# A change to a kernel

A Trainium2 kernel in raw Bass. Each change is traced through the code before it is run; then its result is given, and at the end why.

## The inputs

From the reference program:

~~~python
kernel_name = 'mk_dlrm_tower_d1_rec_r8_7016a3'
~~~

The reference program's inputs, by name, type and shape:

~~~text
dense_ctx: float32 [1024, 16]
ids: int32 [1024, 39]
tbl_0: float32 [1250, 16]
tbl_1: float32 [1000, 16]
tbl_2: float32 [12500, 16]
tbl_3: float32 [1250, 16]
tbl_4: float32 [125000, 16]
tbl_5: float32 [12500, 16]
tbl_6: float32 [1250, 16]
tbl_7: float32 [1250, 16]
tbl_8: float32 [1250, 16]
tbl_9: float32 [1250, 16]
tbl_10: float32 [1000, 16]
tbl_11: float32 [1250, 16]
tbl_12: float32 [1000, 16]
tbl_13: float32 [125000, 16]
tbl_14: float32 [1000, 16]
tbl_15: float32 [125000, 16]
tbl_16: float32 [1250, 16]
tbl_17: float32 [1250, 16]
tbl_18: float32 [12500, 16]
tbl_19: float32 [125000, 16]
tbl_20: float32 [12500, 16]
tbl_21: float32 [12500, 16]
tbl_22: float32 [1250, 16]
tbl_23: float32 [1000, 16]
tbl_24: float32 [1250, 16]
tbl_25: float32 [1000, 16]
tbl_26: float32 [1250, 16]
tbl_27: float32 [125000, 16]
tbl_28: float32 [12500, 16]
tbl_29: float32 [1000, 16]
tbl_30: float32 [1000, 16]
tbl_31: float32 [1000, 16]
tbl_32: float32 [12500, 16]
tbl_33: float32 [1250, 16]
tbl_34: float32 [1250, 16]
tbl_35: float32 [125000, 16]
tbl_36: float32 [125000, 16]
tbl_37: float32 [1250, 16]
tbl_38: float32 [1000, 16]
W_top1: float32 [272, 512]
b_top1: float32 [512]
W_top2: float32 [512, 256]
b_top2: float32 [256]
W_top3: float32 [256, 1]
L0_rec_w0: float32 [39, 39, 128]
L0_rec_w1: float32 [39, 64, 128]
L0_rec_w2: float32 [39, 64, 128]
L0_rec_b0: float32 [128]
L0_rec_b1: float32 [128]
L0_rec_b2: float32 [128]
~~~

## The kernel

This version passes the check below.

~~~python
from contextlib import ExitStack
import concourse.bass as bass
from concourse import mybir
F32 = mybir.dt.float32
F32R = mybir.dt.float32r
I32 = mybir.dt.int32
ALU = mybir.AluOpType
ACT = mybir.ActivationFunctionType
AX_X = mybir.AxisListType.X
P = 128
FIELDS = 39
DIM = 16
BATCH = 1024
SIZE = 128
HALF = SIZE // 2
TILE = 512
SAMPLES = TILE // DIM
TILES = BATCH // SAMPLES
GROUPS = P // FIELDS
SLOTS = -(-FIELDS * SAMPLES // P)
FULL = FIELDS * SAMPLES // SLOTS
ROTATIONS = FIELDS // 2 + 1
C0 = -(-ROTATIONS // GROUPS)
C0_ROWS = [P] * C0
FRONT = FIELDS - C0
BACK = slice(GROUPS * FRONT, P)
BACK_ROWS = P - GROUPS * FRONT
AGAIN = -(-(FRONT + BACK_ROWS - FIELDS) * SAMPLES // SLOTS)
assert BACK_ROWS >= C0 - 1 + ROTATIONS and C0 * GROUPS >= ROTATIONS
C1 = -(-FIELDS // 2)
C1_ROWS = [P] * C1
QUARTER = P // 4
UNIT = 4
NATIVE, OWN, POOL, STACKED = range(4)
UNITS = {
    "0a": (OWN, 0, 3), "0b": (NATIVE, 3, C0),
    "1a": (NATIVE, 12, 16), "1b": (POOL, 0, 4), "1c": (OWN, 8, 12), "1d": (POOL, 4, 8),
    "1e": (NATIVE, 16, C1 - 1), "1s": (STACKED, C1 - 1, C1),
    "2a": (NATIVE, 12, 16), "2b": (POOL, 0, 4), "2c": (NATIVE, 8, 12), "2d": (POOL, 4, 8),
    "2e": (NATIVE, 16, C1 - 1), "2s": (STACKED, C1 - 1, C1),
}
SPLIT = [3, 12, 8]
SPREAD = {
    "p": (0, [[j, 4 + j, 8 + j, 12 + j] for j in range(4)]),
    "q": (4, [[16 + j, 20 + j, 24 + j, 28 + j] for j in range(4)]),
    "r": (8, [[32, 34, 36, 35], [33, 38, 37, 37]]),
}
SPREAD_CHUNKS = 10
READS = {
    "a": [("p", j, False) for j in range(4)], "b": [("q", j, False) for j in range(4)],
    "c": [("p", j, True) for j in range(4)], "d": [("q", j, True) for j in range(4)],
    "e": [("r", 0, False), ("r", 1, False), ("r", 0, True), ("r", 1, True)],
}
START, END = "start", "end"
FORMED = (["0a", "0b", "1a", "1b", "1c", "1d", "1e"],
          ["0a", "0b", "2b", "2a", "2c", "2d", "1a", "1b", "2e", "1c", "1d", "1e"],
          ["2b", "2a", "2d", "2c", "2e"])
HIGHS = (["0a", "1b", "1c", "1d", "1s"],
         ["0a", "2b", "2d", "1b", "2s", "1c", "1d", "1s"],
         ["2b", "2d", "2s"])
OWN_LOWS = (["0a", "1c", "1s"],
            ["0a", "2s", "1c", "1s"],
            ["2s"])
POOL_LOWS = (["1b", "1d"],
             ["2b", "2d", "1b", "1d"],
             ["2b", "2d"])
TAKEN = (["0b", "0a", "1a", "1b", "1c", "1e", "1d", "1s"],
         ["0b", "0a", "2a", "2c", "2b", "1a", "2d", "2e", "2s", "1b", "1c", "1e", "1d", "1s"],
         ["2a", "2c", "2b", "2d", "2e", "2s"])
RING = 4
POOL_RING = 2
def count(steps, t, unit=None, kinds=range(4), ago=0):
    start, turn, end = steps
    def of_kinds(units):
        return sum(UNITS[u][0] in kinds for u in units)
    def upto(units):
        return of_kinds(units[:units.index(unit) + 1]) if unit else 0
    if t is START:
        return upto(start)
    if t is END:
        return of_kinds(start) + of_kinds(turn) * (TILES - 1 - ago) + upto(turn if ago else end)
    return of_kinds(start) + upto(turn) - of_kinds(turn) * ago + t * of_kinds(turn)
def slot(t, unit):
    return (count(FORMED, t if t is START or t is END else 0, unit) - 1) % RING
assert len(FORMED[1]) % RING == 0
assert [UNITS[u][0] for u in FORMED[0][1 - RING:]] == [UNITS[u][0] for u in FORMED[1][1 - RING:]]
H1 = 512
H2 = 256
CTX = 16
TOP_LOADS = 11
WRITES = 3
M1 = H1 // P
M2 = H2 // P
BANK = 512
NH = BATCH // BANK
Z_COLS = (slice(0, BANK), slice(BANK, BATCH - SAMPLES), slice(BATCH - SAMPLES, BATCH))
def tower(nc, table, ids, offsets, ctx_t, w0a, w0b, w1, w2, b0, b1, b2, wt1, bt1, wt2, bt2, wt3, out):
    with ExitStack() as ctx:
        def sb(name, shape, dt=F32):
            return ctx.enter_context(nc.sbuf_tensor(name, shape, dt))
        def sem(name):
            return ctx.enter_context(nc.semaphore(name))
        x0_dram = nc.dram_tensor("x0_rows", [1 + TILES * 2 * FIELDS, TILE], F32, kind="Internal").ap()
        ids_sb = sb("ids_sb", [P, TILES * SLOTS], I32)
        offsets_sb = sb("offsets_sb", [P, SLOTS], I32)
        rows_sb = sb("rows_sb", [P, 2, SLOTS], I32)
        gathered = sb("gathered", [P, 2, SLOTS * DIM])
        x0_rep = sb("x0_rep", [P, TILE])
        prod = sb("prod", [P, RING, UNIT, TILE])
        own_hi = sb("own_hi", [P, UNIT, TILE], F32R)
        own_lo = sb("own_lo", [P, UNIT, TILE], F32R)
        pool_hi = sb("pool_hi", [P, POOL_RING, UNIT, TILE], F32R)
        pool_lo = sb("pool_lo", [P, POOL_RING, UNIT, TILE], F32R)
        stacked = sb("stacked", [P, TILE], F32R)
        direct01 = sb("direct01", [P, TILE])
        direct2 = sb("direct2", [P, TILE])
        w0_sb = sb("w0_sb", [P, C0, SIZE])
        w1_sb = sb("w1_sb", [P, C1 - 1 - SPLIT[1], SIZE])
        w2_sb = sb("w2_sb", [P, C1 - 1 - SPLIT[2], SIZE])
        w0_hi = sb("w0_hi", [P, SPLIT[0], SIZE], F32R)
        w0_lo = sb("w0_lo", [P, SPLIT[0], SIZE], F32R)
        w1_hi = sb("w1_hi", [P, SPLIT[1], SIZE], F32R)
        w1_lo = sb("w1_lo", [P, SPLIT[1], SIZE], F32R)
        w2_hi = sb("w2_hi", [P, SPLIT[2], SIZE], F32R)
        w2_lo = sb("w2_lo", [P, SPLIT[2], SIZE], F32R)
        ws_hi = sb("ws_hi", [P, 2, SIZE], F32R)
        ws_lo = sb("ws_lo", [HALF, 2, SIZE], F32R)
        b0_sb = sb("b0_sb", [P, 1])
        b1_sb = sb("b1_sb", [P, 1])
        b2_sb = sb("b2_sb", [P, 1])
        z = sb("z", [P, 2, BATCH])
        wt1_sb = sb("wt1_sb", [P, 2, H1])
        wt1c_sb = sb("wt1c_sb", [3 * CTX, H1])
        wt2_sb = sb("wt2_sb", [P, M1, H2])
        wt3_sb = sb("wt3_sb", [P, M2])
        bt1_sb = sb("bt1_sb", [P, M1])
        bt2_sb = sb("bt2_sb", [P, M2])
        def staged(slot, rows, chunks):
            return prod[0:rows, slot, :, :].rearrange("p u n -> p (u n)")[:, 0:chunks * SIZE].rearrange(
                "p (c s) -> p c s", s=SIZE)
        w1_staged, w2_staged, w0b_staged = staged(0, P, SPLIT[1]), staged(1, P, SPLIT[2]), staged(2, P, C0)
        ws_staged = staged(3, P, 2)
        with ExitStack() as passing:
            x0_rot = passing.enter_context(
                nc.sbuf_tensor("x0_rot", [P, C0, TILE], F32))
            x0_spread = passing.enter_context(
                nc.sbuf_tensor("x0_spread", [P, 2, SPREAD_CHUNKS, TILE], F32))
        z_hi = sb("z_hi", [P, 2, BATCH], F32R)
        ctx_parts = sb("ctx_parts", [3 * CTX, BATCH], F32R)
        wt1c_parts = sb("wt1c_parts", [3 * CTX, H1], F32R)
        h1_hi0 = sb("h1_hi0", [P, M1, BANK], F32R)
        h1 = sb("h1", [P, M1, BANK])
        ctx_sb = sb("ctx_sb", [3 * CTX, BATCH])
        h1_lo0 = sb("h1_lo0", [P, M1, BANK], F32R)
        h1_hi1 = sb("h1_hi1", [P, M1, BANK], F32R)
        h1_lo1 = sb("h1_lo1", [P, M1, BANK], F32R)
        h1_hi, h1_lo = (h1_hi0, h1_hi1), (h1_lo0, h1_lo1)
        own_hi_flat = own_hi[:, :, :].rearrange("p u n -> p (u n)")
        wt1_hi = own_hi_flat[:, 0:2 * H1].rearrange("p (c n) -> p c n", c=2)
        wt1_lo = own_hi_flat[:, 2 * H1:4 * H1].rearrange("p (c n) -> p c n", c=2)
        z_lo = own_lo[:, :, :].rearrange("p u n -> p (u n)").rearrange("p (c n) -> p c n", c=2)
        wt2_hi, wt2_lo = (x[:, 0, :, :].rearrange("p u n -> p (u n)")[:, 0:M1 * H2].rearrange(
            "p (c n) -> p c n", c=M1) for x in (pool_hi, pool_lo))
        wt1c_hi = x0_rep[0:3 * CTX, :].bitcast(F32R)
        h2 = prod[:, 1, :, :].rearrange("p (m h) n -> p m h n", h=NH)
        y = prod[0:1, 0, 0:NH, :]
        ps = ctx.enter_context(nc.psum_tensor("ps", [P, 8, BANK], F32))
        ps0, ps1, ps2 = (ps[:, i, :] for i in range(3))
        rep_ps = ps[:, 3, :]
        x1 = (ps[:, 4, :], ps[:, 6, :])
        x2 = (ps[:, 5, :], ps[:, 7, :])
        stacked_ps = ps[0:HALF, 7, :]
        BANKS1 = ((6, 0, 3, 4), (0, 1, 5, 2))
        BANKS2 = ((6, 7), (3, 4))
        BANKS3 = (6, 3)
        ids_loaded = sem("ids_loaded")
        rows_ready = sem("rows_ready")
        rows_seen = sem("rows_seen")
        tile_gathered = [sem("tile_gathered_" + half) for half in ("even", "odd")]
        x0_written = [sem("x0_written_" + half) for half in ("even", "odd")]
        rep_loaded = sem("rep_loaded")
        rep_ready = sem("rep_ready")
        rows_in_hbm = sem("rows_in_hbm")
        rot_loaded = {unit: sem("rot_loaded_" + unit) for unit in ("0a", "0b")}
        spread_loaded = {(letter, half): sem("spread_loaded_" + letter + ("_even", "_odd")[half])
                         for letter in SPREAD for half in range(2)}
        w0_loaded = sem("w0_loaded")
        w0b_loaded = sem("w0b_loaded")
        w0_ready = sem("w0_ready")
        w1_loaded = sem("w1_loaded")
        w2_loaded = sem("w2_loaded")
        ws_loaded = sem("ws_loaded")
        whi_ready = sem("whi_ready")
        wlo_ready = sem("wlo_ready")
        biases_loaded = sem("biases_loaded")
        top_loaded = sem("top_loaded")
        prod_ready = sem("prod_ready")
        half_ready = sem("half_ready")
        hi_ready = sem("hi_ready")
        stacked_hi_ready = sem("stacked_hi_ready")
        own_lo_ready = sem("own_lo_ready")
        pool_lo_ready = sem("pool_lo_ready")
        used = {NATIVE: sem("native_used"), OWN: sem("own_used"), POOL: sem("pool_used"),
                STACKED: sem("stacked_used")}
        x1_ready = sem("x1_ready")
        x1_swapped = sem("x1_swapped")
        x2_ready = sem("x2_ready")
        x2_swapped = sem("x2_swapped")
        direct0_ready = sem("direct0_ready")
        direct1_ready = sem("direct1_ready")
        direct2_ready = sem("direct2_ready")
        sum01_done = sem("sum01_done")
        sum2_done = sem("sum2_done")
        z_hi_ready = sem("z_hi_ready")
        z_lo_ready = sem("z_lo_ready")
        top_hi_ready = sem("top_hi_ready")
        top_lo_ready = sem("top_lo_ready")
        h1_done = sem("h1_done")
        h1_hi_ready = sem("h1_hi_ready")
        h1_lo_ready = sem("h1_lo_ready")
        h2_done = sem("h2_done")
        h2_ready = sem("h2_ready")
        y_done = sem("y_done")
        y_ready = sem("y_ready")
        out_written = sem("out_written")
        def x0_rows(t, first, pattern):
            return bass.AP(tensor=x0_dram.tensor, offset=t * (2 * FIELDS * TILE) + (TILE + first), ap=pattern)
        block = ctx.enter_context(nc.Block())
        @block.gpsimd
        def _(pool):
            def low_parts(t, unit):
                _, first, end = UNITS[unit]
                i = POOL_LOWS[0 if t is START else 1].index(unit) % POOL_RING
                pool.wait_ge(hi_ready, count(HIGHS, t, unit, (OWN, POOL)))
                nc.gpsimd.tensor_tensor(pool_lo[:, i, 0:end - first, :], prod[:, slot(t, unit), 0:end - first, :],
                                        pool_hi[:, i, 0:end - first, :].bitcast(F32), ALU.subtract
                                        ).then_inc(pool_lo_ready, 1)
            def look_up(tile, half):
                nc.gpsimd.tensor_tensor(rows_sb[:, half, :], ids_sb[:, bass.ds(tile * SLOTS, SLOTS)], offsets_sb[:],
                                        ALU.add).then_inc(rows_ready, 1)
            def gather(tile, half, first, end):
                if first == 0:
                    pool.wait_ge(rows_ready, tile + 1)
                    pool.sem_inc(rows_seen, 1)
                for j in range(first, end):
                    nc.gpsimd.indirect_dma_start(
                        gathered[:, half, DIM * j:DIM * (j + 1)], None, table[:, :],
                        bass.IndirectOffsetOnAxis(ap=rows_sb[:, half, j:j + 1], axis=0),
                    ).then_inc(tile_gathered[half], 16)
            def rows_free(tile, half):
                pool.wait_ge(x0_written[half], 8 * WRITES * (tile - half))
            EARLY, MIDWAY = 7, 9
            pool.wait_ge(ids_loaded, 32)
            for tile in range(2):
                look_up(tile, tile)
                gather(tile, tile, 0, SLOTS)
            rows_free(2, 0)
            look_up(2, 0)
            low_parts(START, "1b")
            gather(2, 0, 0, SLOTS)
            rows_free(3, 1)
            look_up(3, 1)
            low_parts(START, "1d")
            gather(3, 1, 0, EARLY)
            def turn(t, half):
                low_parts(t, "2b")
                gather(t + 3, 1 - half, EARLY, MIDWAY)
                low_parts(t, "2d")
                low_parts(t, "1b")
                gather(t + 3, 1 - half, MIDWAY, SLOTS)
                rows_free(t + 4, half)
                look_up(t + 4, half)
                low_parts(t, "1d")
                gather(t + 4, half, 0, EARLY)
            with pool.Fori(0, TILES - 5, 2) as t:
                for half in range(2):
                    turn(t + half, half)
            with pool.Fori(TILES - 4, TILES - 3) as t:
                low_parts(t, "2b")
                gather(t + 3, 1, EARLY, MIDWAY)
                low_parts(t, "2d")
                low_parts(t, "1b")
                gather(t + 3, 1, MIDWAY, SLOTS)
                low_parts(t, "1d")
            with pool.Fori(TILES - 3, TILES - 1) as t:
                for unit in POOL_LOWS[1]:
                    low_parts(t, unit)
            for unit in POOL_LOWS[2]:
                low_parts(END, unit)
        @block.sync
        def _(sp):
            sp.dma_start(ids_sb[:], ids).then_inc(ids_loaded, 16)
            sp.dma_start(offsets_sb[:], offsets).then_inc(ids_loaded, 16)
            sp.dma_start(w0_sb[:], w0a).then_inc(w0_loaded, 16)
            sp.dma_start(w0b_staged, w0b).then_inc(w0b_loaded, 16)
            for i, w, w_staged, w_sb, loaded in ((1, w1, w1_staged, w1_sb, w1_loaded),
                                                 (2, w2, w2_staged, w2_sb, w2_loaded)):
                whole = w[0:(C1 - 1) * P, :].rearrange("(c p) s -> p c s", p=P)
                sp.dma_start(w_staged, whole[:, 0:SPLIT[i], :]).then_inc(loaded, 16)
                sp.dma_start(w_sb[:, :, :], whole[:, SPLIT[i]:, :]).then_inc(loaded, 16)
                for g in range(2):
                    sp.dma_start(ws_staged[HALF * g:HALF * (g + 1), i - 1, :], w[(C1 - 1) * P:, :]
                                 ).then_inc(ws_loaded, 16)
            for b, b_sb in ((b0, b0_sb), (b1, b1_sb), (b2, b2_sb)):
                sp.dma_start(b_sb[:], b.rearrange("(s a) -> s a", a=1)).then_inc(biases_loaded, 16)
            def write_x0(tile, half):
                sp.wait_ge(tile_gathered[half], 8 * SLOTS * (tile - half + 2))
                n = SLOTS * DIM
                sp.dma_start(x0_rows(tile, 0, [[n, AGAIN], [FIELDS * TILE, 2], [1, n]]),
                             gathered[0:AGAIN, half, :].unsqueeze(1).to_broadcast([AGAIN, 2, n])
                             ).then_inc(x0_written[half], 16)
                sp.dma_start(x0_rows(tile, AGAIN * n, [[n, FULL - AGAIN], [1, n]]), gathered[AGAIN:FULL, half, :]
                             ).then_inc(x0_written[half], 16)
                rest = FIELDS * TILE - FULL * n
                sp.dma_start(x0_rows(tile, FULL * n, [[rest, 1], [1, rest]]), gathered[FULL:FULL + 1, half, 0:rest]
                             ).then_inc(x0_written[half], 16)
            def load_rotations(t):
                sp.dma_start(x0_rep[0:BACK.start, :], x0_rows(t, 0, [[TILE, FRONT], [0, GROUPS], [1, TILE]])
                             ).then_inc(rep_loaded, 16)
                sp.dma_start(x0_rep[BACK, :], x0_rows(t, FRONT * TILE, [[TILE, BACK_ROWS], [1, TILE]])
                             ).then_inc(rep_loaded, 16)
                for unit in ("0a", "0b"):
                    _, c, end = UNITS[unit]
                    n = (end - c) * TILE
                    sp.dma_start(x0_rot[0:BACK.start, c:end, :],
                                 x0_rows(t, c * TILE, [[TILE, FRONT], [C0 * TILE, GROUPS], [1, n]])
                                 ).then_inc(rot_loaded[unit], 16)
                    sp.dma_start(x0_rot[BACK, c:end, :], x0_rows(t, (FRONT + c) * TILE, [[0, BACK_ROWS], [1, n]])
                                 ).then_inc(rot_loaded[unit], 16)
            def load_spread(t, letter, half):
                first, fields = SPREAD[letter]
                for quarter in range(4):
                    rows = slice(QUARTER * quarter, QUARTER * (quarter + 1))
                    field, step = fields[0][quarter], fields[1][quarter] - fields[0][quarter]
                    sp.dma_start(x0_spread[rows, half, first:first + len(fields), :],
                                 x0_rows(t, field * TILE, [[0, QUARTER], [step * TILE, len(fields)], [1, TILE]])
                                 ).then_inc(spread_loaded[letter, half], 16)
            def reload_spread(t, letter, half):
                last_unit = {"p": "2c", "q": "2d", "r": "2e"}[letter]
                sp.wait_ge(prod_ready, count(FORMED, t, last_unit))
                load_spread(t + 2, letter, half)
            def reload_rotations(tile, half, turn):
                sp.wait_ge(x0_written[half], 8 * WRITES * (tile - half + 2))
                sp.sem_inc(rows_in_hbm, 1)
                sp.wait_ge(prod_ready, count(FORMED, turn, "0b"))
                load_rotations(tile)
            write_x0(0, 0)
            sp.wait_ge(x0_written[0], 16 * WRITES)
            load_rotations(0)
            for letter in SPREAD:
                load_spread(0, letter, 0)
            write_x0(1, 1)
            for i in range(3):
                sp.dma_start(wt1c_sb[CTX * i:CTX * (i + 1)], wt1[2 * P:, :]).then_inc(top_loaded, 16)
            for dst, src in ((wt1_sb[:], wt1[0:2 * P, :].rearrange("(c p) n -> p c n", p=P)),
                             (wt2_sb[:], wt2.rearrange("(c p) n -> p c n", p=P)),
                             (wt3_sb[:], wt3), (bt1_sb[:], bt1), (bt2_sb[:], bt2)):
                sp.dma_start(dst, src).then_inc(top_loaded, 16)
            reload_rotations(1, 1, START)
            sp.wait_ge(x0_written[1], 16 * WRITES)
            for letter in SPREAD:
                load_spread(1, letter, 1)
            write_x0(2, 0)
            def reload(t, half, write=True):
                reload_rotations(t + 2, half, t)
                for letter in SPREAD:
                    reload_spread(t, letter, half)
                if write:
                    write_x0(t + 3, 1 - half)
            with sp.Fori(0, TILES - 5, 2) as t:
                reload(t, 0)
                reload(t + 1, 1)
            reload(TILES - 4, 0)
            reload(TILES - 3, 1, write=False)
            sp.wait_ge(prod_ready, count(FORMED, TILES - 2, "2e"))
            for i in range(3):
                sp.dma_start(ctx_sb[CTX * i:CTX * (i + 1)], ctx_t).then_inc(top_loaded, 16)
            sp.wait_ge(y_ready, NH)
            sp.dma_start(out.rearrange("(h b) a -> a h b", h=NH), y).then_inc(out_written, 16)
            sp.wait_ge(out_written, 16)
        @block.vector
        def _(dve):
            dve.sem_inc(sum01_done, 1)
            dve.sem_inc(sum2_done, 1)
            dve.wait_ge(w0_loaded, 16)
            dve.wait_ge(w0b_loaded, 16)
            nc.vector.tensor_tensor(w0_sb[:], w0_sb[:], w0b_staged, ALU.add).then_inc(w0_ready, 1)
            for i, (w, w_hi, w_lo) in enumerate(((w0_sb[:, 0:SPLIT[0], :], w0_hi, w0_lo),
                                                 (w1_staged, w1_hi, w1_lo), (w2_staged, w2_hi, w2_lo),
                                                 (ws_staged[0:HALF], ws_hi[0:HALF], ws_lo))):
                dve.wait_ge(whi_ready, i + 1)
                nc.vector.tensor_tensor(w_lo[:], w, w_hi[:].bitcast(F32), ALU.subtract).then_inc(wlo_ready, 1)
            dve.wait_ge(wlo_ready, 4)
            def products(t, unit, chunk_rows, left, right, half=None):
                units = FORMED[0] if t is START else FORMED[1] + FORMED[2 if t is END else 1]
                place = len(units) - 1 - units[::-1].index(unit) - RING
                if place >= 0:
                    holder = units[place]
                    ago = int(t is not START and place < len(FORMED[1]))
                    if UNITS[holder][0] == NATIVE:
                        dve.wait_ge(used[NATIVE], count(TAKEN, t, holder, [NATIVE], ago))
                    elif UNITS[holder][0] == OWN:
                        dve.wait_ge(own_lo_ready, count(OWN_LOWS, t, holder, ago=ago))
                    else:
                        dve.wait_ge(pool_lo_ready, count(POOL_LOWS, t, holder, ago=ago))
                    if holder[1] == "e":
                        dve.wait_ge(own_lo_ready, count(OWN_LOWS, t, holder[0] + "s", ago=ago))
                _, first, end = UNITS[unit]
                end += unit[1] == "e"
                full = sum(chunk_rows[c] == chunk_rows[0] for c in range(first, end))
                parts = ((first, full), (first + full, end - first - full))
                if unit[1] == "e":
                    parts = ((first, UNIT // 2), (first + UNIT // 2, UNIT // 2))
                if half is not None:
                    parts = ((first + half * UNIT // 2, UNIT // 2),)
                for c, m in parts:
                    if m:
                        rows = chunk_rows[c]
                        last = nc.vector.tensor_tensor(prod[0:rows, slot(t, unit), c - first:c - first + m, :],
                                                       left(rows, c, m), right(rows, c, m), ALU.mult)
                last.then_inc(half_ready if half == 0 else prod_ready, 1)
            def low_parts(t, unit, rows=P):
                _, first, end = UNITS[unit]
                dve.wait_ge(hi_ready, count(HIGHS, t, unit, (OWN, POOL)))
                nc.vector.tensor_tensor(own_lo[0:rows, 0:end - first, :], prod[0:rows, slot(t, unit), 0:end - first, :],
                                        own_hi[0:rows, 0:end - first, :].bitcast(F32), ALU.subtract
                                        ).then_inc(own_lo_ready, 1)
            def stacked_low_parts(t, unit=None):
                i = slot(t, unit[0] + "e") if unit else slot(START, "1e")
                dve.wait_ge(stacked_hi_ready, 2 * count(HIGHS, t, unit, (STACKED,)))
                nc.vector.tensor_tensor(stacked[HALF:P, :], prod[0:HALF, i, UNIT - 1, :],
                                        stacked_ps, ALU.subtract).then_inc(own_lo_ready, 1)
            def same(x):
                return lambda rows, c, m: x[0:rows, :].unsqueeze(1).to_broadcast([rows, m, TILE])
            def chunks_of(x):
                return lambda rows, c, m: x[0:rows, c:c + m, :]
            def layer0(t, tile):
                dve.wait_ge(rep_ready, tile + 1)
                for unit in ("0a", "0b"):
                    dve.wait_ge(rot_loaded[unit], 32 * (tile + 1))
                    products(t, unit, C0_ROWS, chunks_of(x0_rot), same(rep_ps))
                    if unit == "0a" and t is not START:
                        stacked_low_parts(t)
                low_parts(t, "0a")
            def form(t, tile, place, unit, x, half=None):
                reads = READS[unit[1]]
                first = UNITS[unit][1]
                letter, _, swapped = reads[0]
                if x is x1 and not swapped:
                    dve.wait_ge(spread_loaded[letter, place], 32 * (tile - place + 2))
                def spread(rows, c, m):
                    c = SPREAD[letter][0] + reads[c - first][1]
                    return x0_spread[0:rows, place, c:c + m, :]
                def factor(rows, c, m):
                    return same(x[reads[c - first][2]])(rows, c, m)
                products(t, unit, C1_ROWS, spread, factor, half)
            def form_first(t, tile, place):
                form(t, tile, place, "2a", x2, half=0)
                form(t, tile, place, "2b", x2)
                form(t, tile, place, "2a", x2, half=1)
            def sum_dims(z_out, src):
                return nc.vector.tensor_reduce(z_out, src.rearrange("p (b d) -> p b d", d=DIM), AX_X, ALU.add)
            def sum01(t):
                dve.wait_ge(direct0_ready, t + 1)
                dve.wait_ge(direct1_ready, t + 1)
                sum_dims(z[:, 0, bass.ds(t * SAMPLES, SAMPLES)], direct01[:, :]).then_inc(sum01_done, 1)
            def sum2(t):
                dve.wait_ge(direct2_ready, t + 2)
                sum_dims(z[:, 1, bass.ds(t * SAMPLES, SAMPLES)], direct2[:, :]).then_inc(sum2_done, 1)
            layer0(START, 0)
            dve.wait_ge(x1_ready, 2)
            for unit in ("1a", "1b", "1c", "1d"):
                if unit == "1c":
                    dve.wait_ge(x1_swapped, 4)
                form(START, 0, 0, unit, x1)
            low_parts(START, "1c")
            form(START, 0, 0, "1e", x1)
            dve.wait_ge(pool_lo_ready, 1)
            def turn(t, half):
                layer0(t, t + 1)
                dve.wait_ge(x2_ready, 2 * (t + 1))
                form_first(t, t, half)
                dve.wait_ge(x2_swapped, 4 * (t + 1))
                form(t, t, half, "2c", x2)
                form(t, t, half, "2d", x2)
                sum01(t)
                dve.wait_ge(x1_ready, 2 * (t + 2))
                form(t, t + 1, 1 - half, "1a", x1)
                form(t, t + 1, 1 - half, "1b", x1)
                form(t, t, half, "2e", x2)
                dve.wait_ge(x1_swapped, 4 * (t + 2))
                form(t, t + 1, 1 - half, "1c", x1)
                stacked_low_parts(t, "2s")
                form(t, t + 1, 1 - half, "1d", x1)
                low_parts(t, "1c")
                form(t, t + 1, 1 - half, "1e", x1)
                sum2(t)
            with dve.Fori(0, TILES - 2, 2) as t:
                turn(t, 0)
                turn(t + 1, 1)
            with dve.Fori(TILES - 2, TILES - 1) as t:
                turn(t, 0)
            last = TILES - 1
            stacked_low_parts(END)
            def low(dst, src, hi):
                return nc.vector.tensor_tensor(dst, src, hi.bitcast(F32), ALU.subtract)
            def z_low_parts(i):
                cols = Z_COLS[i]
                dve.wait_ge(z_hi_ready, i + 1)
                low(z_lo[:, :, cols], z[:, :, cols], z_hi[:, :, cols]).then_inc(z_lo_ready, 1)
            dve.wait_ge(top_hi_ready, 1)
            low(wt1c_parts[0:2 * CTX, :], wt1c_sb[0:2 * CTX, :], wt1c_hi[0:2 * CTX, :]).then_inc(top_lo_ready, 1)
            dve.wait_ge(top_hi_ready, 2)
            rows = slice(2 * CTX, 3 * CTX)
            low(ctx_parts[rows, :], ctx_sb[rows, :], ctx_parts[rows, :]).then_inc(top_lo_ready, 1)
            dve.wait_ge(top_hi_ready, 5)
            low(wt1_lo, wt1_sb[:], wt1_hi).then_inc(top_lo_ready, 1)
            z_low_parts(0)
            dve.wait_ge(x2_ready, 2 * TILES)
            form_first(END, last, 1)
            dve.wait_ge(x2_swapped, 4 * TILES)
            for unit in ("2d", "2c", "2e"):
                form(END, last, 1, unit, x2)
            stacked_low_parts(END, "2s")
            sum01(last)
            def h1_low_parts(n):
                for m in range(M1):
                    dve.wait_ge(h1_hi_ready, 2 * (M1 * n + m + 1))
                    low(h1_lo[n][:, m, :], h1[:, m, :], h1_hi[n][:, m, :]).then_inc(h1_lo_ready, 1)
            h1_low_parts(0)
            dve.wait_ge(top_hi_ready, 6)
            low(wt2_lo, wt2_sb[:], wt2_hi).then_inc(top_lo_ready, 1)
            z_low_parts(1)
            sum2(last)
            z_low_parts(2)
            h1_low_parts(1)
            for n in range(NH):
                dve.wait_ge(y_done, n + 1)
                nc.vector.tensor_copy(y[:, n, :], ps[0:1, BANKS3[n], :]).then_inc(y_ready, 1)
        @block.tensor
        def _(pe):
            LAYERS = ((C0_ROWS, w0_sb, 0, w0_hi, w0_lo, ps0),
                      (C1_ROWS, w1_sb, SPLIT[1], w1_hi, w1_lo, ps1),
                      (C1_ROWS, w2_sb, SPLIT[2], w2_hi, w2_lo, ps2))
            def contract(t, unit):
                layer = int(unit[0])
                chunk_rows, w_native, native_first, w_hi, w_lo, out_ps = LAYERS[layer]
                of_layer = [u for u in TAKEN[0 if t is START else 2 if t is END else 1] if u[0] == unit[0]]
                start, stop = unit == of_layer[0], unit == of_layer[-1]
                kind, first, end = UNITS[unit]
                if unit == "2a":
                    pe.wait_ge(half_ready, TILES if t is END else t + 1)
                elif kind == NATIVE:
                    pe.wait_ge(prod_ready, count(FORMED, t, unit))
                elif kind == POOL:
                    pe.wait_ge(pool_lo_ready, count(POOL_LOWS, t, unit))
                else:
                    pe.wait_ge(own_lo_ready, count(OWN_LOWS, t, unit))
                if kind == STACKED:
                    nc.tensor.matmul(out_ps, ws_hi[:, layer - 1, :], stacked[:, :], start=start, stop=False)
                    mm = nc.tensor.matmul(out_ps, ws_lo[:, layer - 1, :], stacked[0:HALF, :], start=False, stop=stop)
                    mm.then_inc(used[STACKED], 1)
                    return
                i = (count(POOL_LOWS, t if t is START or t is END else 0, unit) - 1) % POOL_RING if kind == POOL else 0
                for c in range(first, end):
                    rows = slice(0, chunk_rows[c])
                    begin, finish = start and c == first, stop and c == end - 1
                    if unit == "2a" and c == first + UNIT // 2:
                        pe.wait_ge(prod_ready, count(FORMED, t, unit))
                    if kind == NATIVE:
                        mm = nc.tensor.matmul(out_ps, w_native[rows, c - native_first, :],
                                              prod[rows, slot(t, unit), c - first, :], start=begin, stop=finish)
                    else:
                        hi, lo = ((own_hi[rows, c - first, :], own_lo[rows, c - first, :]) if kind == OWN else
                                  (pool_hi[rows, i, c - first, :], pool_lo[rows, i, c - first, :]))
                        nc.tensor.matmul(out_ps, w_hi[rows, c, :], lo, start=begin, stop=False)
                        nc.tensor.matmul(out_ps, w_lo[rows, c, :], hi, start=False, stop=False)
                        mm = nc.tensor.matmul(out_ps, w_hi[rows, c, :], hi, start=False, stop=finish)
                mm.then_inc(used[kind], 1)
            pe.wait_ge(w0_ready, 1)
            pe.wait_ge(wlo_ready, 4)
            pe.wait_ge(w1_loaded, 32)
            pe.wait_ge(w2_loaded, 32)
            def keep_busy(n):
                for _ in range(n):
                    nc.tensor.matmul(ps2, w0_sb[:, 0, :], w0_sb[:, 0:TILE // SIZE, :].rearrange(
                        "p c s -> p (c s)"), start=True, stop=True)
            pe.wait_ge(x0_written[0], 16 * WRITES)
            keep_busy(9)
            for unit in TAKEN[0]:
                if unit == "1a":
                    keep_busy(4)
                elif unit == "1b":
                    keep_busy(5)
                contract(START, unit)
            with pe.Fori(0, TILES - 1) as t:
                for unit in TAKEN[1]:
                    if unit == "0b":
                        pe.wait_ge(direct0_ready, t + 1)
                    elif unit == "2a":
                        pe.wait_ge(direct2_ready, t + 1)
                    elif unit == "1a":
                        pe.wait_ge(direct1_ready, t + 1)
                    contract(t, unit)
            def mlp1(n):
                cols = slice(BANK * n, BANK * (n + 1))
                for m in range(M1):
                    outs = slice(P * m, P * (m + 1))
                    bank = ps[:, BANKS1[n][m], :]
                    for c in range(2):
                        nc.tensor.matmul(bank, wt1_hi[:, c, outs], z_lo[:, c, cols], start=(c == 0), stop=False)
                        nc.tensor.matmul(bank, wt1_lo[:, c, outs], z_hi[:, c, cols], start=False, stop=False)
                        nc.tensor.matmul(bank, wt1_hi[:, c, outs], z_hi[:, c, cols], start=False, stop=False)
                    nc.tensor.matmul(bank, wt1c_parts[:, outs], ctx_parts[:, cols],
                                     start=False, stop=True).then_inc(h1_done, 1)
            def mlp2(n):
                for m in range(M2):
                    outs = slice(P * m, P * (m + 1))
                    bank = ps[:, BANKS2[n][m], :]
                    for c in range(M1):
                        pe.wait_ge(h1_lo_ready, M1 * n + (M1 if n == 0 else c + 1))
                        nc.tensor.matmul(bank, wt2_hi[:, c, outs], h1_lo[n][:, c, :], start=(c == 0), stop=False)
                        nc.tensor.matmul(bank, wt2_lo[:, c, outs], h1_hi[n][:, c, :], start=False, stop=False)
                        mm = nc.tensor.matmul(bank, wt2_hi[:, c, outs], h1_hi[n][:, c, :],
                                              start=False, stop=(c == M1 - 1))
                    mm.then_inc(h2_done, 1)
            def mlp3(n):
                for c in range(M2):
                    pe.wait_ge(h2_ready, M2 * n + c + 1)
                    mm = nc.tensor.matmul(ps[0:1, BANKS3[n], :], wt3_sb[:, c:c + 1], h2[:, c, n, :],
                                          start=(c == 0), stop=(c == M2 - 1))
                mm.then_inc(y_done, 1)
            pe.wait_ge(z_lo_ready, 1)
            pe.wait_ge(top_lo_ready, 3)
            pe.wait_ge(top_hi_ready, 5)
            mlp1(0)
            pe.wait_ge(direct2_ready, TILES)
            for unit in TAKEN[2]:
                contract(END, unit)
            pe.wait_ge(top_lo_ready, 4)
            mlp2(0)
            pe.wait_ge(z_lo_ready, 3)
            mlp1(1)
            mlp3(0)
            mlp2(1)
            mlp3(1)
        @block.scalar
        def _(act):
            def relu(dst, src, bias):
                return nc.scalar.activation(dst, src, ACT.Relu, bias=bias)
            def copy(dst, src):
                return nc.scalar.activation(dst, src, ACT.Copy)
            LOW, HIGH = slice(0, HALF), slice(HALF, SIZE)
            def high_parts(t, unit, rows=P):
                kind, first, end = UNITS[unit]
                formed = unit[0] + "e" if kind == STACKED else unit
                act.wait_ge(prod_ready, count(FORMED, t, formed))
                ring = POOL_RING if kind == POOL else 1
                n = count(TAKEN, t if t is START or t is END else 0, unit, [kind])
                if n > ring:
                    act.wait_ge(used[kind], count(TAKEN, t, unit, [kind]) - ring)
                if kind == STACKED:
                    src = prod[:, slot(t, formed), UNIT - 1, :]
                    for dst in (stacked_ps.bitcast(F32R), stacked[0:HALF, :]):
                        copy(dst, src[0:HALF, :]).then_inc(stacked_hi_ready, 1)
                    return
                hi = own_hi if kind == OWN else pool_hi[:, (n - 1) % POOL_RING, :, :]
                dst, src = hi[0:rows, 0:end - first, :], prod[0:rows, slot(t, unit), 0:end - first, :]
                copy(dst, src).then_inc(hi_ready, 1)
            def copy_rep(tile):
                act.wait_ge(rep_loaded, 32 * (tile + 1))
                copy(rep_ps, x0_rep[:, :]).then_inc(rep_ready, 1)
            def next_factor(out_ps, bias, x, x_ready):
                for half in (LOW, HIGH):
                    relu(x[0][half, :], out_ps[LOW, :], bias[LOW, :]).then_inc(x_ready, 1)
            def swapped_factor(out_ps, bias, x, x_swapped):
                for quarter in range(4):
                    dst = slice(QUARTER * quarter, QUARTER * (quarter + 1))
                    src = slice(QUARTER, HALF) if quarter % 2 == 0 else slice(0, QUARTER)
                    relu(x[1][dst, :], out_ps[src, :], bias[src, :]).then_inc(x_swapped, 1)
            def direct_outputs(tile, out_ps, bias, direct, direct_ready):
                act.wait_ge(sum01_done, tile + 1)
                relu(direct, out_ps[HIGH, :], bias[HIGH, :]).then_inc(direct_ready, 1)
            def factor1(t):
                act.wait_ge(used[OWN], count(TAKEN, t, "0a", [OWN]))
                next_factor(ps0, b0_sb, x1, x1_ready)
            def factor1_swapped():
                swapped_factor(ps0, b0_sb, x1, x1_swapped)
            def direct0(tile):
                direct_outputs(tile, ps0, b0_sb, direct01[LOW, :], direct0_ready)
            def outputs1(t, tile):
                act.wait_ge(used[STACKED], count(TAKEN, t, None, [STACKED]))
                next_factor(ps1, b1_sb, x2, x2_ready)
                swapped_factor(ps1, b1_sb, x2, x2_swapped)
            def direct1(tile):
                direct_outputs(tile, ps1, b1_sb, direct01[HIGH, :], direct1_ready)
            def outputs2(t, tile):
                act.wait_ge(used[STACKED], count(TAKEN, t, "2s", [STACKED]))
                act.wait_ge(sum2_done, tile + 1)
                relu(direct2[:, :], ps2, b2_sb[:, :]).then_inc(direct2_ready, 1)
            act.sem_inc(direct2_ready, 1)
            act.wait_ge(w0_ready, 1)
            copy(w0_hi[:], w0_sb[:, 0:SPLIT[0], :]).then_inc(whi_ready, 1)
            act.wait_ge(w1_loaded, 32)
            copy(w1_hi[:], w1_staged).then_inc(whi_ready, 1)
            act.wait_ge(w2_loaded, 32)
            copy(w2_hi[:], w2_staged).then_inc(whi_ready, 1)
            act.wait_ge(ws_loaded, 64)
            copy(ws_hi[:], ws_staged).then_inc(whi_ready, 1)
            act.wait_ge(biases_loaded, 16 * 3)
            copy_rep(0)
            high_parts(START, "0a")
            factor1(START)
            factor1_swapped()
            direct0(0)
            high_parts(START, "1b")
            high_parts(START, "1c")
            high_parts(START, "1d")
            copy_rep(1)
            high_parts(START, "1s")
            def turn(t, last=False):
                high_parts(t, "0a")
                outputs1(t, t)
                high_parts(t, "2b")
                direct1(t)
                factor1(t)
                high_parts(t, "2d")
                factor1_swapped()
                direct0(t + 1)
                high_parts(t, "1b")
                high_parts(t, "2s")
                high_parts(t, "1c")
                high_parts(t, "1d")
                outputs2(t, t)
                if not last:
                    copy_rep(t + 2)
                high_parts(t, "1s")
            with act.Fori(0, TILES - 2) as t:
                turn(t)
            turn(TILES - 2, last=True)
            act.wait_ge(top_loaded, 16 * TOP_LOADS)
            copy(wt1c_hi, wt1c_sb[:]).then_inc(top_hi_ready, 1)
            copy(ctx_parts[:, :], ctx_sb[:]).then_inc(top_hi_ready, 1)
            act.wait_ge(top_lo_ready, 1)
            for rows in (slice(0, CTX), slice(2 * CTX, 3 * CTX)):
                copy(wt1c_parts[rows, :], wt1c_hi[rows, :].bitcast(F32)).then_inc(top_hi_ready, 1)
            act.wait_ge(used[OWN], count(TAKEN, END, None, [OWN]))
            copy(wt1_hi, wt1_sb[:]).then_inc(top_hi_ready, 1)
            def z_high_parts(cols):
                copy(z_hi[:, :, cols], z[:, :, cols]).then_inc(z_hi_ready, 1)
            act.wait_ge(sum01_done, TILES)
            act.wait_ge(sum2_done, TILES)
            z_high_parts(Z_COLS[0])
            def h1_outputs(n, m):
                act.wait_ge(h1_done, M1 * n + m + 1)
                if n:
                    act.wait_ge(h1_lo_ready, M1)
                for dst in (h1, h1_hi[n]):
                    relu(dst[:, m, :], ps[:, BANKS1[n][m], :], bt1_sb[:, m:m + 1]).then_inc(h1_hi_ready, 1)
            def h2_outputs(n):
                for m in range(M2):
                    act.wait_ge(h2_done, M2 * n + m + 1)
                    relu(h2[:, m, n, :], ps[:, BANKS2[n][m], :], bt2_sb[:, m:m + 1]).then_inc(h2_ready, 1)
            outputs1(END, TILES - 1)
            direct1(TILES - 1)
            z_high_parts(Z_COLS[1])
            high_parts(END, "2b")
            h1_outputs(0, 0)
            high_parts(END, "2d")
            h1_outputs(0, 1)
            h1_outputs(0, 2)
            high_parts(END, "2s")
            h1_outputs(0, 3)
            act.wait_ge(used[POOL], count(TAKEN, END, "2b", [POOL]))
            copy(wt2_hi, wt2_sb[:]).then_inc(top_hi_ready, 1)
            outputs2(END, TILES - 1)
            act.wait_ge(sum01_done, TILES + 1)
            act.wait_ge(sum2_done, TILES + 1)
            z_high_parts(Z_COLS[2])
            h2_outputs(0)
            for m in range(M1):
                h1_outputs(1, m)
            h2_outputs(1)
def kernel(**inputs):
    import numpy as np
    import concourse.bacc as bacc
    from concourse.bass_utils import run_bass_kernel_spmd
    a = {k: np.asarray(v) for k, v in inputs.items()}
    tables = [a[f"tbl_{f}"] for f in range(FIELDS)]
    starts = np.cumsum([0] + [t.shape[0] for t in tables[:-1]]).astype(np.int32)
    place = np.minimum(np.arange(P * SLOTS), FIELDS * SAMPLES - 1)
    ids = a["ids"].reshape(TILES, SAMPLES, FIELDS).transpose(0, 2, 1).reshape(TILES, FIELDS * SAMPLES)
    ids = ids[:, place].reshape(TILES, P, SLOTS).transpose(1, 0, 2).reshape(P, TILES * SLOTS)
    offsets = starts[place // SAMPLES].reshape(P, SLOTS)
    w0 = a["L0_rec_w0"]
    w0a = np.zeros((P, C0, SIZE), np.float32)
    w0b = np.zeros((P, C0, SIZE), np.float32)
    for i in range(FIELDS):
        for r in range(ROTATIONS):
            k = (i + r) % FIELDS
            p, c = (GROUPS * i + r // C0, r % C0) if i < FRONT else (BACK.start + i - FRONT + r, i - FRONT)
            w0a[p, c] = w0[i, k]
            if r:
                w0b[p, c] = w0[k, i]
    def paired(w, layer):
        def rows(letter, chunk, swapped):
            return np.concatenate([w[field, QUARTER * h:QUARTER * (h + 1)] for field, h in
                                   zip(SPREAD[letter][1][chunk], (1, 0, 1, 0) if swapped else (0, 1, 0, 1))])
        chunks = {first + n: rows(*read) for u, (kind, first, end) in UNITS.items()
                  if u[0] == layer and kind != STACKED
                  for n, read in enumerate(READS[u[1]][0:end - first])}
        return np.concatenate([chunks[c] for c in range(C1 - 1)] + [rows(*READS["e"][-1])[0:HALF]])
    host = {
        "table": np.concatenate(tables, axis=0),
        "ids": ids, "offsets": offsets,
        "ctx_t": a["dense_ctx"].T,
        "w0a": w0a, "w0b": w0b,
        "w1": paired(a["L0_rec_w1"].reshape(FIELDS, HALF, SIZE), "1"),
        "w2": paired(a["L0_rec_w2"].reshape(FIELDS, HALF, SIZE), "2"),
        "b0": a["L0_rec_b0"], "b1": a["L0_rec_b1"], "b2": a["L0_rec_b2"],
        "wt1": a["W_top1"], "bt1": a["b_top1"].reshape(M1, P).T,
        "wt2": a["W_top2"], "bt2": a["b_top2"].reshape(M2, P).T,
        "wt3": a["W_top3"].reshape(M2, P).T,
    }
    host = {k_: np.ascontiguousarray(v) for k_, v in host.items()}
    nc = bacc.Bacc("TRN2", target_bir_lowering=False, num_devices=1)
    args = [nc.dram_tensor(k_, v.shape, mybir.dt.from_np(v.dtype), kind="ExternalInput").ap() for k_, v in host.items()]
    args.append(nc.dram_tensor("out", (BATCH, 1), F32, kind="ExternalOutput").ap())
    tower(nc, *args)
    result = run_bass_kernel_spmd(nc, [host], core_ids=[0])
    return result.results[0]["out"]
~~~

## The check

Each version is built for the chip and then run in the instruction-level simulator with its race detector on. The run must end, and the outputs must be finite and agree with the reference within bounds. A version can fail by a data race, a semaphore race, a deadlock, NaN or inf, wrong values, a read of memory that it has not written, or a refusal by the build. The simulator fills memory that was never written with NaN and refuses most reads of bytes that still belong to an earlier tile.

## Change 1, to the kernel above

~~~diff
--- before.py
+++ after.py
@@ -64,7 +64,7 @@
 POOL_LOWS = (["1b", "1d"],
              ["2b", "2d", "1b", "1d"],
              ["2b", "2d"])
-TAKEN = (["0b", "0a", "1a", "1b", "1c", "1e", "1d", "1s"],
+TAKEN = (["0a", "0b", "1a", "1b", "1c", "1e", "1d", "1s"],
          ["0b", "0a", "2a", "2c", "2b", "1a", "2d", "2e", "2s", "1b", "1c", "1e", "1d", "1s"],
          ["2a", "2c", "2b", "2d", "2e", "2s"])
 RING = 4
@@ -124,7 +124,7 @@
         w2_hi = sb("w2_hi", [P, SPLIT[2], SIZE], F32R)
         w2_lo = sb("w2_lo", [P, SPLIT[2], SIZE], F32R)
         ws_hi = sb("ws_hi", [P, 2, SIZE], F32R)
-        ws_lo = sb("ws_lo", [HALF, 2, SIZE], F32R)
+        ws_lo = sb("ws_lo", [P, 2, SIZE], F32R)
         b0_sb = sb("b0_sb", [P, 1])
         b1_sb = sb("b1_sb", [P, 1])
         b2_sb = sb("b2_sb", [P, 1])
@@ -146,8 +146,8 @@
             x0_spread = passing.enter_context(
                 nc.sbuf_tensor("x0_spread", [P, 2, SPREAD_CHUNKS, TILE], F32))
         z_hi = sb("z_hi", [P, 2, BATCH], F32R)
-        ctx_parts = sb("ctx_parts", [3 * CTX, BATCH], F32R)
-        wt1c_parts = sb("wt1c_parts", [3 * CTX, H1], F32R)
+        ctx_parts = sb("ctx_parts", [P, BATCH], F32R)
+        wt1c_parts = sb("wt1c_parts", [P, H1], F32R)
         h1_hi0 = sb("h1_hi0", [P, M1, BANK], F32R)
         h1 = sb("h1", [P, M1, BANK])
         ctx_sb = sb("ctx_sb", [3 * CTX, BATCH])
@@ -213,6 +213,7 @@
         sum2_done = sem("sum2_done")
         z_hi_ready = sem("z_hi_ready")
         z_lo_ready = sem("z_lo_ready")
+        top_zeroed = sem("top_zeroed")
         top_hi_ready = sem("top_hi_ready")
         top_lo_ready = sem("top_lo_ready")
         h1_done = sem("h1_done")
@@ -256,11 +257,11 @@
                 gather(tile, tile, 0, SLOTS)
             rows_free(2, 0)
             look_up(2, 0)
+            gather(2, 0, 0, SLOTS)
             low_parts(START, "1b")
-            gather(2, 0, 0, SLOTS)
+            low_parts(START, "1d")
             rows_free(3, 1)
             look_up(3, 1)
-            low_parts(START, "1d")
             gather(3, 1, 0, EARLY)
             def turn(t, half):
                 low_parts(t, "2b")
@@ -285,6 +286,9 @@
             with pool.Fori(TILES - 3, TILES - 1) as t:
                 for unit in POOL_LOWS[1]:
                     low_parts(t, unit)
+            pool.wait_ge(prod_ready, count(FORMED, TILES - 2, "0b"))
+            nc.gpsimd.memset(wt1c_parts[:, :].bitcast(F32), 0.0).then_inc(top_zeroed, 1)
+            nc.gpsimd.memset(ctx_parts[:, :].bitcast(F32), 0.0).then_inc(top_zeroed, 1)
             for unit in POOL_LOWS[2]:
                 low_parts(END, unit)
         @block.sync
@@ -385,12 +389,13 @@
             dve.wait_ge(w0_loaded, 16)
             dve.wait_ge(w0b_loaded, 16)
             nc.vector.tensor_tensor(w0_sb[:], w0_sb[:], w0b_staged, ALU.add).then_inc(w0_ready, 1)
-            for i, (w, w_hi, w_lo) in enumerate(((w0_sb[:, 0:SPLIT[0], :], w0_hi, w0_lo),
-                                                 (w1_staged, w1_hi, w1_lo), (w2_staged, w2_hi, w2_lo),
-                                                 (ws_staged[0:HALF], ws_hi[0:HALF], ws_lo))):
+            for i, (w, w_hi, w_lo) in enumerate(((w0_sb[:, 0:SPLIT[0], :], w0_hi[:], w0_lo[:]),
+                                                 (w1_staged, w1_hi[:], w1_lo[:]), (w2_staged, w2_hi[:], w2_lo[:]),
+                                                 (ws_staged[0:HALF], ws_hi[0:HALF], ws_lo[0:HALF]))):
                 dve.wait_ge(whi_ready, i + 1)
-                nc.vector.tensor_tensor(w_lo[:], w, w_hi[:].bitcast(F32), ALU.subtract).then_inc(wlo_ready, 1)
-            dve.wait_ge(wlo_ready, 4)
+                nc.vector.tensor_tensor(w_lo, w, w_hi.bitcast(F32), ALU.subtract).then_inc(wlo_ready, 1)
+            nc.vector.memset(ws_lo[HALF:P].bitcast(F32), 0.0).then_inc(wlo_ready, 1)
+            dve.wait_ge(wlo_ready, 5)
             def products(t, unit, chunk_rows, left, right, half=None):
                 units = FORMED[0] if t is START else FORMED[1] + FORMED[2 if t is END else 1]
                 place = len(units) - 1 - units[::-1].index(unit) - RING
@@ -439,9 +444,12 @@
                 for unit in ("0a", "0b"):
                     dve.wait_ge(rot_loaded[unit], 32 * (tile + 1))
                     products(t, unit, C0_ROWS, chunks_of(x0_rot), same(rep_ps))
-                    if unit == "0a" and t is not START:
+                    if unit == "0a" and t is START:
+                        low_parts(t, "0a")
+                    elif unit == "0a":
                         stacked_low_parts(t)
-                low_parts(t, "0a")
+                if t is not START:
+                    low_parts(t, "0a")
             def form(t, tile, place, unit, x, half=None):
                 reads = READS[unit[1]]
                 first = UNITS[unit][1]
@@ -558,7 +566,7 @@
                     pe.wait_ge(own_lo_ready, count(OWN_LOWS, t, unit))
                 if kind == STACKED:
                     nc.tensor.matmul(out_ps, ws_hi[:, layer - 1, :], stacked[:, :], start=start, stop=False)
-                    mm = nc.tensor.matmul(out_ps, ws_lo[:, layer - 1, :], stacked[0:HALF, :], start=False, stop=stop)
+                    mm = nc.tensor.matmul(out_ps, ws_lo[:, layer - 1, :], stacked[:, :], start=False, stop=stop)
                     mm.then_inc(used[STACKED], 1)
                     return
                 i = (count(POOL_LOWS, t if t is START or t is END else 0, unit) - 1) % POOL_RING if kind == POOL else 0
@@ -578,7 +586,7 @@
                         mm = nc.tensor.matmul(out_ps, w_hi[rows, c, :], hi, start=False, stop=finish)
                 mm.then_inc(used[kind], 1)
             pe.wait_ge(w0_ready, 1)
-            pe.wait_ge(wlo_ready, 4)
+            pe.wait_ge(wlo_ready, 5)
             pe.wait_ge(w1_loaded, 32)
             pe.wait_ge(w2_loaded, 32)
             def keep_busy(n):
@@ -586,7 +594,7 @@
                     nc.tensor.matmul(ps2, w0_sb[:, 0, :], w0_sb[:, 0:TILE // SIZE, :].rearrange(
                         "p c s -> p (c s)"), start=True, stop=True)
             pe.wait_ge(x0_written[0], 16 * WRITES)
-            keep_busy(9)
+            keep_busy(10)
             for unit in TAKEN[0]:
                 if unit == "1a":
                     keep_busy(4)
@@ -682,7 +690,10 @@
                 act.wait_ge(sum01_done, tile + 1)
                 relu(direct, out_ps[HIGH, :], bias[HIGH, :]).then_inc(direct_ready, 1)
             def factor1(t):
-                act.wait_ge(used[OWN], count(TAKEN, t, "0a", [OWN]))
+                if t is START:
+                    act.wait_ge(used[NATIVE], count(TAKEN, t, "0b", [NATIVE]))
+                else:
+                    act.wait_ge(used[OWN], count(TAKEN, t, "0a", [OWN]))
                 next_factor(ps0, b0_sb, x1, x1_ready)
             def factor1_swapped():
                 swapped_factor(ps0, b0_sb, x1, x1_swapped)
@@ -739,8 +750,9 @@
                 turn(t)
             turn(TILES - 2, last=True)
             act.wait_ge(top_loaded, 16 * TOP_LOADS)
+            act.wait_ge(top_zeroed, 2)
             copy(wt1c_hi, wt1c_sb[:]).then_inc(top_hi_ready, 1)
-            copy(ctx_parts[:, :], ctx_sb[:]).then_inc(top_hi_ready, 1)
+            copy(ctx_parts[0:3 * CTX, :], ctx_sb[:]).then_inc(top_hi_ready, 1)
             act.wait_ge(top_lo_ready, 1)
             for rows in (slice(0, CTX), slice(2 * CTX, 3 * CTX)):
                 copy(wt1c_parts[rows, :], wt1c_hi[rows, :].bitcast(F32)).then_inc(top_hi_ready, 1)
~~~

### Trace

**Step 1, the hunks in order.**
- `TAKEN[0]`: PE takes "0a" before "0b" in START (bank ps0; semaphores `used`).
- `ws_lo` goes from 64 to 128 partitions.
- `ctx_parts` and `wt1c_parts` go from 48 to 128 partitions.
- New semaphore `top_zeroed`.
- Pool prologue: `gather(2, 0, 0, SLOTS)` moves before the low parts of "1b", and the low parts of "1d" move before `rows_free(3, 1)`.
- Pool epilogue: a wait on `prod_ready` and two memsets, each incrementing `top_zeroed`.
- DVE weight lows: APs are passed directly, plus a memset of `ws_lo[HALF:P]`; `wlo_ready` reaches 5.
- `layer0`: in START the low parts of "0a" run between products "0a" and "0b".
- Stacked low matmul contracts 128 rows.
- PE waits `wlo_ready` 5; `keep_busy(10)`.
- `factor1(START)` waits on `used[NATIVE]`.
- ACT waits `top_zeroed` 2 and copies into `ctx_parts[0:48]`.

**Step 2, the PE order in START.** `of_layer` for layer 0 is ["0a", "0b"]. The first matmul of "0a" (chunk 0, low operand) has start=True, and chunk 6 of "0b" has stop=True. All of them write ps0, 128 partitions by 512 columns, so the first clears the whole region and the rest accumulate. "0a" waits `own_lo_ready` 1; "0b" waits `prod_ready` 2. The kind counts are unchanged: natives remain 0b, 1a, 1e, and OWN units remain 0a, 1c. Every `count(TAKEN, ...)` keeps its value, the loop's offsets included.

**Step 3, does ACT read ps0 too early?** `factor1(START)` waits `used[NATIVE]` >= 1. That increment sits on the last matmul of "0b", now the final matmul of the layer. The Trainium skill, on TensorE, states that matmuls start and complete in program order, so "0a" is complete as well. The old wait on `used[OWN]` would have fired before "0b"; its replacement covers the new order. The following PE work writes ps2 (`keep_busy(4)`) and ps1. Bank 0 is next started at t=0 by "0b", behind `direct0_ready` 1.

**Step 4, DVE in START.** Product "0a" writes slot 0 and brings `prod_ready` to 1. ACT has done `copy_rep(0)`, then `high_parts(START, "0a")` on `prod_ready` 1 gives `hi_ready` 1. DVE's `low_parts` waits for that 1, so both `prod` slot 0 and `own_hi` are complete, and it raises `own_lo_ready` to 1. Then product "0b" goes to slot 1, `prod_ready` 2. ACT does not need "0b" for that first high part, so no cycle arises. Later, "1c" reuses slot 0 behind `own_lo_ready` 1 and "1d" reuses slot 1 behind `used[NATIVE]` 1. Does the low part of "1c" overwrite `own_lo` under PE? It waits `hi_ready` 3, which ACT gives after `used[OWN]` >= 1. `rep_ps` is rewritten only after ACT has seen `prod_ready` 6, past product "0b". At t=0 and in the loop the `else` branches reproduce the old sequence.

**Step 5, the Pool prologue.** SLOTS is 10. `rows_free(2, 0)` waits `x0_written[0]` 48, so `gathered` half 0 and `rows_sb` half 0 are free. `look_up(2, 0)` gives `rows_ready` 3 and the gather waits for 3. The moved gather writes only half 0, whose tile 0 rows have left for DRAM. Can the increments on `tile_gathered[0]` disturb SP's wait for 160? SP had passed it before issuing the writes that Pool waited on. The next wait is 320, exactly both gathers.

Can the early low parts of "1d" block? They need `hi_ready` 4: ACT high parts 0a, 1b, 1c, 1d. These need DVE products through "1d", x1, the swapped factor and `used[OWN]` 1. Tile 0's spread loads are already issued; none depends on gather 3. SP's `write_x0(2, 0)` needs gather 2, issued earlier than before. `rows_free(3, 1)` needs `x0_written[1]` 48 from tile 1, gathered earlier. Pool then enters turn 0 with the same seven gathers of tile 3 issued. No cycle here. Reading `pool_hi[0]` and `pool_hi[1]` is safe with ring 2, since each low part waits its high part.

**Step 6, the weight lows.** The four subtracts have whole-AP outputs matching the earlier shapes: `ws_lo[0:HALF]` is [64, 2, 128] against `ws_hi[0:HALF]` and `ws_staged[0:HALF]`. The memset covers partitions 64 to 127 with fp32 zeros, disjoint from them. Five increments, and only waits for 5 exist; PE and DVE both use 5. No wait of 4 on `wlo_ready` remains.

**Step 7, the stacked matmul.** Rows 64..127 of `stacked` are written by `stacked_low_parts`, and PE waits `own_lo_ready` for them before the first stacked matmul. They are finite. Their weights are zero, so the sum is unchanged, and both operands now span 128 partitions. `used[STACKED]` still follows this last read, and the next ACT write of `stacked` waits on it; DVE's write follows `stacked_hi_ready`, which comes after that.

**Step 8, space and aliases.** A tensor with fewer partitions already reserves its bytes on all 128, so nothing grows. `x0_rot` has C0=7 chunks: 7*512*4 = 14336 bytes. In the reused region `z_hi` takes 8192, `ctx_parts` 4096, `wt1c_parts` 2048, in total 14336. All lie over `x0_rot` if the freed space is refilled in order. Who still reads it? The last readers are products "0a" and "0b" for tile 31, in turn 30. Pool waits `count(FORMED, 30, "0b")` = 7 + 2 + 30*12 = 369, exactly the completion of that "0b". The prior count is 7 + 30*12 = 367, then 368 for "0a" and 369 for "0b"; the first half product of "2a" goes to `half_ready` and does not disturb it. The tile 31 DMAs into `x0_rot` were complete before those products via `rot_loaded` 1024.

**Step 9, the memsets against later writers.** ACT waits `top_zeroed` 2 before `top_hi_ready` 1. DVE writes `wt1c_parts[0:32]` only after that, and `ctx_parts[32:48]` after `top_hi_ready` 2. ACT's later rows of `wt1c_parts` follow `top_lo_ready` 1. PE waits `top_lo_ready` 3 and `top_hi_ready` 5, so every row is ordered for it. Rows 48..127 of both are zero, so `wt1c_parts[:, outs]` with `ctx_parts[:, cols]` adds zero products. Without these memsets those rows would hold old `x0_rot` data; the memset spans all 128 partitions.

**Step 10, deadlock at the tail.** Pool reaches the memsets after the low part of "1d" at t=30, which depends only on ACT's high part inside turn 30. ACT waits for `top_zeroed` after that turn. Pool's END low parts of "2b" and "2d" follow, and ACT issues their high parts later. No loop.

**Step 11, legality.** GpSimd memset writes SBUF only, which it may do. DVE memset at start partition 64 over 64 partitions is aligned to a quadrant. One question stays: fp32r matmul operands partly written through a `.bitcast(F32)` memset, where the passing code writes such operands as F32R. The Trainium skill does not say that this is refused. The value 0.0 is exact in either form, and no printed line rejects it.

**Step 12, weighing.** No race, cycle or wrong count was found. The riskiest new access is the Pool memset over dead `x0_rot` bytes, closed by `pool.wait_ge(prod_ready, count(FORMED, TILES - 2, "0b"))`, and toward ACT by `act.wait_ge(top_zeroed, 2)`. A residual doubt is a builder rule about the dtype that fills fp32r operands. The forecast is a pass.

Verdict before the run: it passes the check (chance of passing: 84 in 100).

### Result

The version passed the check.

## Why change 1 passed

A near version read memory that it had not written, or went out of bounds:

~~~text
RuntimeError: Attempt to read data for sbuf tensor wt1c_parts (id: 44) accessed memory that's potentially conflicting with
  - x0_rot (line 144, 
~~~

From that version to this one:

~~~diff
--- before.py
+++ after.py
@@ -252,6 +252,4 @@
                 pool.wait_ge(x0_written[half], 8 * WRITES * (tile - half))
             EARLY, MIDWAY = 7, 9
-            nc.gpsimd.memset(ctx_parts[:, :].bitcast(F32), 0.0).then_inc(top_zeroed, 1)
-            nc.gpsimd.memset(wt1c_parts[:, :].bitcast(F32), 0.0).then_inc(top_zeroed, 1)
             pool.wait_ge(ids_loaded, 32)
             for tile in range(2):
@@ -289,4 +287,7 @@
                 for unit in POOL_LOWS[1]:
                     low_parts(t, unit)
+            pool.wait_ge(prod_ready, count(FORMED, TILES - 2, "0b"))
+            nc.gpsimd.memset(wt1c_parts[:, :].bitcast(F32), 0.0).then_inc(top_zeroed, 1)
+            nc.gpsimd.memset(ctx_parts[:, :].bitcast(F32), 0.0).then_inc(top_zeroed, 1)
             for unit in POOL_LOWS[2]:
                 low_parts(END, unit)
~~~

The likeliest place to break is the zero fill. `wt1c_parts` and `ctx_parts` take over bytes of `x0_rot`, and the last matmul of each `mlp1` bank now reads all 128 rows of both, while the copies and subtracts write only rows 0 to 47. Rows 48 to 127 therefore depend on the memsets alone.

The near version issued them at the start of the Pool block. SP's `load_rotations` then wrote `x0_rot` over the same bytes. The message reports a read of `wt1c_parts` conflicting with `x0_rot`; the reader is likely the matmul on `wt1c_parts[:, outs]`. It shows a stale owner, not an ordering fault.

This version puts the memsets after Pool's last loop and after `pool.wait_ge(prod_ready, count(FORMED, TILES - 2, "0b"))`, which is 7 + 2 + 30*12 = 369. That is the product of the last `x0_rot` read, and its rotation DMAs had completed through `rot_loaded` 1024. `act.wait_ge(top_zeroed, 2)` then keeps the real rows behind the zeros. The deciding rule, that the simulator refuses most reads of bytes last written as another tensor, comes from the message and the stated check.

The new START order holds too: `factor1` waits for "0b", and the Trainium skill, on TensorE, has matmuls complete in program order.

The trace in hindsight. The forecast was right. Steps 8 and 9 decided it: the sum 8192 + 4096 + 2048 = 14336 equals `x0_rot`'s 7*512*4, the wait of 369 recounts, and the memsets cover rows that nothing else fills. Step 8 rested on an allocation order taken as "if the freed space is refilled in order"; the near version's message confirms the overlap for `wt1c_parts`, while that for `ctx_parts` is likely. Step 11's open doubt, a `.bitcast(F32)` memset feeding fp32r operands, is settled for the build and the simulator by the pass; a chip run is not run.

To carry over. When a matmul is widened onto zero-padded rows of a tensor that reuses another tensor's bytes, check that the zero fill comes after the old tensor's last write and last read, before the matmul reads those rows, and, where it spans the real rows too, before the first real write of the new one.
